# A change to a kernel

A Trainium2 kernel in raw Bass for eight cores. Each change is traced through the code before it is run; then its result is given, and at the end why.

## The inputs

From the reference program:

~~~python
kernel_name = 'mk_seq_preln_d1_jaxref_2048_332231'
def setup_inputs(seed: int = 0):
    np.random.seed(seed)
    _w = jnp.asarray
    def _L0_attn_setup():
        import jax, jax.numpy as jnp
        import numpy as np
        B, S, QD = (2, 4096, 2048)
        H, D = (32, 64)
        INNER = H * D
        key = jax.random.key(seed)
        ks = jax.random.split(key, 6)
        scale = 1.0 / np.sqrt(QD)
        return {'hidden_states': jax.random.normal(ks[0], (B, S, QD), dtype=jnp.float32), 'Wq': jax.random.normal(ks[1], (QD, INNER), dtype=jnp.float32) * scale, 'Wk': jax.random.normal(ks[2], (QD, INNER), dtype=jnp.float32) * scale, 'Wv': jax.random.normal(ks[3], (QD, INNER), dtype=jnp.float32) * scale, 'Wo': jax.random.normal(ks[4], (INNER, QD), dtype=jnp.float32) * (1.0 / np.sqrt(INNER)), 'bo': jax.random.normal(ks[5], (QD,), dtype=jnp.float32) * 0.01}
    _L0_attn_in = _L0_attn_setup()
    def _L0_ffn_setup():
        import jax, jax.numpy as jnp
        import numpy as np
        E, TOP_K, D, H = (8, 2, 2048, 1408)
        B, S = (2, 2048)
        key = jax.random.key(seed)
        ks = jax.random.split(key, 8)
        x = jax.random.normal(ks[0], (B, S, D), dtype=jnp.float32)
        gate_w = jax.random.normal(ks[1], (E, D), dtype=jnp.float32) * (1.0 / np.sqrt(D))
        gate_b = jax.random.normal(ks[2], (E,), dtype=jnp.float32) * 0.01
        bias = jnp.zeros((E,), dtype=jnp.float32)
        w1 = jax.random.normal(ks[3], (E, H, D), dtype=jnp.float32) * (1.0 / np.sqrt(D))
        b1 = jax.random.normal(ks[4], (E, H), dtype=jnp.float32) * 0.01
        w2 = jax.random.normal(ks[5], (E, D, H), dtype=jnp.float32) * (1.0 / np.sqrt(H))
        b2 = jax.random.normal(ks[6], (E, D), dtype=jnp.float32) * 0.01
        return {'x': x, 'gate_w': gate_w, 'gate_b': gate_b, 'bias': bias, 'w1': w1, 'b1': b1, 'w2': w2, 'b2': b2}
    _L0_ffn_in = _L0_ffn_setup()
    _d = {
        "L0_attn_hidden_states": _L0_attn_in["hidden_states"],
        "L0_attn_Wq": _L0_attn_in["Wq"],
        "L0_attn_Wk": _L0_attn_in["Wk"],
        "L0_attn_Wv": _L0_attn_in["Wv"],
        "L0_attn_Wo": _L0_attn_in["Wo"],
        "L0_attn_bo": _L0_attn_in["bo"],
        "L0_ffn_gate_w": _L0_ffn_in["gate_w"],
        "L0_ffn_gate_b": _L0_ffn_in["gate_b"],
        "L0_ffn_bias": _L0_ffn_in["bias"],
        "L0_ffn_w1": _L0_ffn_in["w1"],
        "L0_ffn_b1": _L0_ffn_in["b1"],
        "L0_ffn_w2": _L0_ffn_in["w2"],
        "L0_ffn_b2": _L0_ffn_in["b2"],
    }
    _x0 = _d["L0_attn_hidden_states"]
    _d["L0_attn_hidden_states"] = jax.random.normal(jax.random.fold_in(jax.random.key(seed), 1), (1, 8192, 2048), dtype=_x0.dtype)
    del _x0
    return _d
~~~

## The kernel

This version passes the check below. Parts that the changes do not touch are left out, as marked.

~~~python
import contextlib
import numpy as np
import ml_dtypes
import concourse.bass as bass
import concourse.mybir as mybir
from concourse.bass_utils import run_bass_kernel_spmd
F32 = mybir.dt.float32
BF16 = mybir.dt.bfloat16
I32 = mybir.dt.int32
U32 = mybir.dt.uint32
AF = mybir.ActivationFunctionType
ALU = mybir.AluOpType
AX = mybir.AxisListType
NCORES = 8
TOK = 1024
NTT = TOK // 128
D = 2048
NDT = D // 128
NPAIR = 16
FF = 1408
NHT = 11
NE = 8
KV_TOK = 8192
NKT = KV_TOK // 128
NG = NKT // 4
NB = 2 * NTT + NE - 1
EPS = 1e-5
FC = [(0, 512), (512, 1024), (1024, 1408)]
HG = [(0, 4), (4, 8), (8, 11)]
FAR = 1000000.0
def build_nc():
    nc = bass.Bass("TRN2", target_bir_lowering=False,
                   dynamic_dma_scratch_size=16384)
    def din(name, shape, dt=F32):
        return nc.dram_tensor(name, shape, dt, kind="ExternalInput").ap()
    def dtmp(name, shape, dt=BF16):
        return nc.dram_tensor(name, shape, dt, kind="Internal").ap()
    xr = din("xr", [TOK, D])
    xt = din("xt", [NKT, 128, D])
# ... lines 40 to 53 left out
    out = nc.dram_tensor("out", [TOK, D], F32, kind="ExternalOutput").ap()
# ... lines 55 to 60 left out
    xct = dtmp("xct", [NTT, 128, D])
    xn2 = dtmp("xn2", [TOK, D])
    RW = nc.alloc_sbuf_tensor("RW", [128, 65536], BF16)
    RX = nc.alloc_sbuf_tensor("RX", [128, 16384], BF16)
    RM = nc.alloc_sbuf_tensor("RM", [128, 10272], F32)
    RB = nc.alloc_sbuf_tensor("RB", [128, 1024], F32)
    cb = nc.alloc_sbuf_tensor("cb", [128, 512], BF16)
    cf = nc.alloc_sbuf_tensor("cf", [128, 162], F32)
    gw = nc.alloc_sbuf_tensor("gw", [128, NDT * NE], BF16)
    std = nc.alloc_sbuf_tensor("std", [128, NKT], F32)
    mv = nc.alloc_sbuf_tensor("mv", [128, 2], F32)
    rstd = nc.alloc_sbuf_tensor("rstd", [128, NKT], F32)
    st = nc.alloc_sbuf_tensor("st", [128, 24], F32)
    ve = nc.alloc_sbuf_tensor("ve", [128, 8], F32)
    sd = nc.alloc_sbuf_tensor("sd", [128, 8], F32)
    gbb = nc.alloc_sbuf_tensor("gbb", [128, 16], F32)
    PS = nc.alloc_psum_tensor("PS", [128, 4096], F32)
    def bank(b, n=512):
        return PS[:, 512 * b:512 * b + n]
    def bank16(b):
        return PS[:].bitcast(BF16)[:, 1024 * b:1024 * b + 1024]
# ... lines 82 to 84 left out
    ones = cb[:, 384:512]
# ... lines 86 to 89 left out
    eps_c = cf[:, 146:147]
    teps_c = cf[:, 147:148]
    rm16 = RM[:].bitcast(BF16)
    def wspace(s, n=8192):
        return RW[:, 8192 * s:8192 * s + n]
    def xc_slot(n):
        return RX[:, 2048 * (n % 8):2048 * (n % 8) + 2048]
    def xt_slot(n):
        return RM[:, 2048 * (n % 2):2048 * (n % 2) + 2048]
    def mean_bc(n):
        return RM[:, 4096 + 128 * (n % 2):4096 + 128 * (n % 2) + 128]
    xsum = RM[:, 4352:4480]
    qsum = RM[:, 4480:4608]
    def xpart(k):
        return rm16[:, 9216 + 128 * k:9216 + 128 * k + 128]
    def qpart(k):
        return rm16[:, 9600 + 128 * k:9600 + 128 * k + 128]
    def k_slot(q, t):
        o = 12288 + 512 * (4 * (q % 2) + t)
        return rm16[:, o:o + 512]
    def v_slot(q, t):
        o = 12288 + 4096 + 520 * (4 * (q % 2) + t)
        return rm16[:, o:o + 520]
    v_all = rm16[:, 16384:16384 + 4160]
    thr = RB[:, 0:1024]
    def xcT(dt, c):
        return RW[:, 0:16384].rearrange("p (t k) -> p t k", t=NTT)[
            :, 4 * c:4 * c + 4, 128 * dt:128 * dt + 128]
    def wq_pair(p):
        return RW[:, 16384 + 2048 * p:16384 + 2048 * p + 2048]
    def wo_pair(p):
        o = 49152 + 2048 * p if p < 8 else 16384 + 2048 * (p - 8)
        return RW[:, o:o + 2048]
    def attnT(p):
        return RX[:, 1024 * p:1024 * p + 1024]
    def x1_tile(t):
        if t < 2:
            return RM[:, 2048 * t:2048 * t + 2048]
        rwf = RW[:].bitcast(F32)
        if t < 6:
            return rwf[:, 2048 * (t - 2):2048 * (t - 2) + 2048]
        return rwf[:, 16384 + 2048 * (t - 6):16384 + 2048 * (t - 6) + 2048]
# ... lines 132 to 134 left out
    def qT(p):
        return rm16[:, 16384 + 1024 * (p % 2):16384 + 1024 * (p % 2) + 1024]
    dn = RM[:, 9216:10240]
    def xn2_t(t):
        return rm16[:, 12288 + 2048 * (t % 2):12288 + 2048 * (t % 2) + 2048]
    def xn2T_t(t):
        return rm16[:, 16384 + 2048 * (t % 2):16384 + 2048 * (t % 2) + 2048]
# ... lines 142 to 179 left out
    def xg(b):
        return RX[:, 6144 + 2048 * (b % 2):6144 + 2048 * (b % 2) + 2048]
    def xTb(b):
        return RX[:, 10240 + 2048 * (b % 2):10240 + 2048 * (b % 2) + 2048]
    def ybuf(b):
        return RM[:, 2048 * (b % 2):2048 * (b % 2) + 2048]
    def b1_bc(b):
        o = 8192 if b % 2 == 0 else 17920
        return rm16[:, o:o + FF]
# ... lines 189 to 193 left out
    def sem(name):
        return ctx.enter_context(nc.semaphore(name))
    const_in = sem("const_in")
    gw_in = sem("gw_in")
    bb_cast = sem("bb_cast")
    w_in = [sem("w_in%d" % c) for c in range(8)]
    wq_cast = sem("wq_cast")
    wo_cast = sem("wo_cast")
    we_cast = sem("we_cast")
    xt_in = [sem("xt_in%d" % i) for i in range(2)]
    xct_out = sem("xct_out")
    xct_in = sem("xct_in")
    wq_in = [sem("wq_in%d" % i) for i in range(4)]
    wo_in = [sem("wo_in%d" % i) for i in range(4)]
# ... lines 208 to 220 left out
    act_self = sem("act_self")
    vones = sem("vones")
    xpart_rdy = sem("xpart_rdy")
    qpart_rdy = sem("qpart_rdy")
    sum_mm = sem("sum_mm")
    sub_done = sem("sub_done")
    xc_rdy = sem("xc_rdy")
    sq_done = sem("sq_done")
    sq_red = sem("sq_red")
    rstd_rdy = sem("rstd_rdy")
    proj_mm = sem("proj_mm")
    bank_evac = sem("bank_evac")
    kv_mm = sem("kv_mm")
    kvl_rdy = sem("kvl_rdy")
# ... lines 235 to 270 left out
    yt_done = sem("yt_done")
    y_rdy = sem("y_rdy")
    NI = NG * 32
    sums_before = [(0, None), (1, 0)]
    sums_after = {0: (2, 1), 1: (3, 2), 2: (None, 3),
                  5: (4, None), 11: (5, 4), 18: (6, 5), 24: (7, 6)}
    for g in range(1, NG):
        for j in range(4):
            n = 4 * (g + 1) + j
            if n <= NKT:
                sums_after[32 * g + 8 * j] = (n if n < NKT else None, n - 1)
    sums_at = sorted(sums_after)
    def turn(i):
        return i + len(sums_before) + sum(1 for k in sums_at if k < i)
    mean_use, std_use = {}, {}
    for k, (m, v) in enumerate(sums_before):
        mean_use[m], std_use[v] = k + 1, k + 1
    for i in sums_at:
        m, v = sums_after[i]
        mean_use[m], std_use[v] = turn(i) + 2, turn(i) + 2
    def sync_program(E):
        E.dma_start(out=cb[:], in_=cbf).then_inc(const_in, 16)
        E.dma_start(out=cf[:], in_=cf32).then_inc(const_in, 16)
        E.dma_start(out=gbb[:, 0:NE], in_=gate_b.to_broadcast([128, NE])).then_inc(const_in, 16)
        E.dma_start(out=gbb[:, NE:2 * NE], in_=bias_e.to_broadcast([128, NE])).then_inc(const_in, 16)
        for n in range(NKT):
            if n >= 2:
                if n - 2 < NTT:
                    E.wait_ge(xc_rdy, 2 * (n - 2) + 2)
                    E.dma_start(out=xct[n - 2], in_=xc_slot(n - 2)).then_inc(xct_out, 16)
                E.wait_ge(sq_red, n - 1)
            E.dma_start(out=xt_slot(n), in_=xt[n]).then_inc(xt_in[n % 2], 16)
        last = 32 * (NG - 1)
        E.wait_ge(xct_out, 16 * NTT)
        E.wait_ge(proj_mm, last + 8)
        E.dma_start(out=RW[:, 0:16384].rearrange("p (t k) -> p t k", t=NTT),
                    in_=xct.rearrange("t p k -> p t k")).then_inc(xct_in, 16)
        E.wait_ge(wq_cast, 16 * 4)
        for s in range(4):
            E.wait_ge(proj_mm, last + 4 * (s + 3))
            E.dma_start(out=wspace(2 + s).rearrange("p (a k) -> p a k", a=4),
                        in_=wqb[4 * s:4 * s + 4].rearrange("a p k -> p a k")
                        ).then_inc(wq_in[s], 16)
        E.wait_ge(wo_cast, 16 * 4)
        E.wait_ge(proj_mm, NI)
        for s in range(2):
            E.dma_start(out=wspace(6 + s).rearrange("p (a k) -> p a k", a=4),
                        in_=wob[512 * s:512 * s + 512, :].rearrange("(a p) k -> p a k", p=128)
                        ).then_inc(wo_in[s], 16)
        E.wait_ge(sq_red, NKT)
        E.wait_ge(rstd_rdy, NKT)
        E.dma_start(out=bo_bc, in_=bo.to_broadcast([128, D])).then_inc(bo_in, 16)
        for t in range(2):
            E.dma_start(out=x1_tile(t), in_=xr[128 * t:128 * t + 128, :]).then_inc(x1_in[t], 16)
# ... lines 325 to 333 left out
        E.dma_start(out=w1p[2], in_=w1b[2][0:128, :]).then_inc(we_first[2], 16)
        for t in range(NTT - 1):
            E.wait_ge(ln2_nat, t + 1)
            E.dma_start(out=xn2[128 * t:128 * t + 128, :], in_=xn2_t(t)).then_inc(xn2_out[t % 2], 16)
            E.dma_start(out=out[128 * t:128 * t + 128, :], in_=x1_tile(t)).then_inc(out_head if t < 2 else out_init, 16)
        E.wait_ge(wo_mm, 4 * NTT)
        E.dma_start(out=w1p[0], in_=w1b[0][0:128, :]).then_inc(we_first[0], 16)
        t = NTT - 1
        E.wait_ge(ln2_nat, t + 1)
        E.dma_start(out=xn2[128 * t:128 * t + 128, :], in_=xn2_t(t)).then_inc(xn2_out[t % 2], 16)
        E.dma_start(out=w1p[1], in_=w1b[1][0:128, :]).then_inc(we_first[1], 16)
        E.wait_ge(bb_cast, 32)
        E.wait_ge(xb_rdy, NTT)
        E.dma_start(out=b1_bc(0), in_=b1b[0:1, :].to_broadcast([128, FF])).then_inc(b_first, 16)
        E.dma_start(out=b2_bc, in_=b2b[0:1, :].to_broadcast([128, D])).then_inc(b_first, 16)
        for i in range(3):
            E.dma_start(out=w2p[i], in_=w2b[i][0:128, :]).then_inc(we_first[3 + i], 16)
        E.dma_start(out=out[128 * t:128 * t + 128, :], in_=x1_tile(t)).then_inc(out_init, 16)
# ... lines 352 to 354 left out
    def gpsimd_program(E):
        last_tok = E.to_reg(TOK - 1)
        last_row = E.to_reg(NE * 128 - 1)
        last_exp = E.to_reg(NE - 1)
        E.memset(v_all, 1.0).then_inc(vones, 1)
        for c in range(8):
            w = wk if c % 2 == 0 else wv
            E.dma_start(out=wspace(c), in_=w[c // 2]).then_inc(w_in[c], 16)
        E.dma_start(out=gw[:], in_=gwt).then_inc(gw_in, 16)
        E.dma_start(out=b1b, in_=b1).then_inc(bb_cast, 16)
        E.dma_start(out=b2b, in_=b2).then_inc(bb_cast, 16)
        m = 0
        def pace():
            E.wait_ge(proj_mm, 32 + (15 * m) // 2)
        for s in range(4):
            pace()
            E.dma_start(out=wqb[4 * s:4 * s + 4].rearrange("a p k -> (a p) k"),
                        in_=wq[4 * s:4 * s + 4].rearrange("a p k -> (a p) k")).then_inc(wq_cast, 16)
            m += 1
        for s in range(4):
            pace()
            E.dma_start(out=wob[512 * s:512 * s + 512, :],
                        in_=wo[512 * s:512 * s + 512, :]).then_inc(wo_cast, 16)
            m += 1
        for e in range(NE):
            for c in range(3):
                pace()
                E.dma_start(out=w1b[c][128 * e:128 * e + 128, :], in_=w1[c][e]).then_inc(we_cast, 16)
                m += 1
            for g in range(3):
                pace()
                E.dma_start(out=w2b[g][128 * e:128 * e + 128, :], in_=w2[g][e]).then_inc(we_cast, 16)
                m += 1
        E.wait_ge(bo_in, 16)
        for t in range(NTT):
            E.wait_ge(x1_in[t], 16)
            E.tensor_tensor(x1_tile(t), x1_tile(t), bo_bc, ALU.add).then_inc(xb_rdy, 1)
        E.wait_ge(wo_mm, 4 * NTT)
        E.memset(RX[:, 6144:10240], 0.0).then_inc(xg_zero, 1)
# ... lines 394 to 397 left out
        def gather(b):
            E.indirect_dma_start(
                out=xg(b), out_offset=None, in_=xn2,
                in_offset=bass.IndirectOffsetOnAxis(ap=idx[:, b:b + 1], axis=0),
                bounds_check=last_tok, oob_is_err=False).then_inc(xg_in[b % 2], 16)
        def load(dst, table, ix, b, bound, s):
            E.indirect_dma_start(
                out=dst, out_offset=None, in_=table,
                in_offset=bass.IndirectOffsetOnAxis(ap=ix[:, b:b + 1], axis=0),
                bounds_check=bound, oob_is_err=False).then_inc(s, 16)
        gather(0)
        gather(1)
        E.wait_ge(widx_rdy, 1)
        for b in range(NB):
# ... lines 412 to 433 left out
            E.indirect_dma_start(
                out=out, out_offset=bass.IndirectOffsetOnAxis(ap=idx[:, b:b + 1], axis=0),
                in_=ybuf(b), in_offset=None, bounds_check=last_tok, oob_is_err=False,
                compute_op=ALU.add).then_inc(y_out, 16)
    def vector_program(E):
        done = [0]
        def step(ins):
            ins.then_inc(dve_self, 1)
            done[0] += 1
            E.wait_ge(dve_self, done[0])
        def in_parts(total, part, rdy):
            step(E.tensor_copy(part(0), total))
            step(E.tensor_sub(total, total, part(0)))
            step(E.tensor_copy(part(1), total))
            step(E.tensor_sub(total, total, part(1)))
            E.tensor_copy(part(2), total).then_inc(rdy, 1)
        def sum_x(n):
            E.wait_ge(xt_in[n % 2], 16 * (n // 2 + 1))
            step(E.reduce_sum(xsum, xt_slot(n).rearrange("p (dt k) -> p k dt", dt=NDT), axis=AX.X))
            in_parts(xsum, xpart, xpart_rdy)
        E.wait_ge(const_in, 16 * 4)
        step(E.tensor_add(gbb[:, 0:NE], gbb[:, 0:NE], gbb[:, NE:2 * NE]))
        sum_x(0)
        for n in range(NKT):
            if n >= 1:
                E.wait_ge(bank_evac, std_use[n - 1])
                E.reciprocal(rstd[:, n - 1:n], std[:, n - 1:n]).then_inc(rstd_rdy, 1)
            E.wait_ge(bank_evac, mean_use[n])
            xv = xt_slot(n).rearrange("p (dt k) -> p dt k", dt=NDT)
            E.tensor_tensor(xv, xv, mean_bc(n).unsqueeze(1).to_broadcast([128, NDT, 128]),
                            ALU.subtract).then_inc(sub_done, 1)
            if n + 1 < NKT:
                sum_x(n + 1)
            E.wait_ge(sq_done, 2 * n + 2)
            ins = E.reduce_sum(qsum, xt_slot(n).rearrange("p (dt k) -> p k dt", dt=NDT), axis=AX.X)
            ins.then_inc(sq_red, 1)
            E.wait_ge(sq_red, n + 1)
            in_parts(qsum, qpart, qpart_rdy)
        E.wait_ge(bank_evac, std_use[NKT - 1])
        E.reciprocal(rstd[:, NKT - 1:NKT], std[:, NKT - 1:NKT]).then_inc(rstd_rdy, 1)
        E.wait_ge(kv_mm, 4 * NG)
        for bk in range(6):
            np_ = 3 if bk < 5 else 1
            acc = bank(bk)[:, 0:129 * np_].rearrange("p (a k) -> p a k", k=129)
            mb = bmask.unsqueeze(1).to_broadcast([128, np_, 128])
            E.tensor_tensor(
                kvl[:, 384 * bk:384 * bk + 128 * np_].rearrange("p (a k) -> p a k", k=128),
# ... lines 481 to 485 left out
        for p in range(NPAIR):
            E.wait_ge(att_mm, p + 1)
            E.tensor_tensor(dn, PS[:, 2048:3072], thr, ALU.max).then_inc(den_rdy, 1)
            E.wait_ge(den_inv, p + 1)
            E.tensor_mul(attnT(p), PS[:, 1024:2048], dn).then_inc(att_mul, 1)
        def res_chunk(t, c):
            bk = ((6, 7, 0, 1) if t % 2 == 0 else (2, 3, 4, 5))[c]
            xs = x1_tile(t)[:, 512 * c:512 * c + 512]
            if c == 0:
                E.wait_ge(xb_rdy, t + 1)
            E.wait_ge(wo_mm, 4 * t + c + 1)
            E.tensor_tensor(xs, bank(bk), xs, ALU.add).then_inc(res_add, 1)
            E.wait_ge(res_add, 4 * t + c + 1)
            ins = E.bn_stats(st[:, 6 * c:6 * c + 6], xs)
            if c == 3:
                step(ins)
        def ln2(t):
            step(E.bn_aggr(mv[:, 0:2], st[:, 0:24]))
            E.tensor_scalar_add(ve[:, 4:5], mv[:, 1:2], EPS).then_inc(ln2_ve, 1)
            E.wait_ge(ln2_sd, t + 1)
            if t >= 1:
                E.wait_ge(ln2_nat, t)
            step(E.reciprocal(ve[:, 6:7], sd[:, 4:5]))
            E.scalar_tensor_tensor(ve[:, 7:8], mv[:, 0:1], -1.0, ve[:, 6:7],
                                   ALU.mult, ALU.mult).then_inc(ln2_ab, 1)
        def t2_evac(t):
            a0 = 6 if t % 2 == 0 else 2
            E.wait_ge(t2_mm, 2 * t + 1)
            if t >= 2:
                E.wait_ge(gate_mm, t - 1)
            E.tensor_copy(xn2T_t(t)[:, 0:1024], bank16(a0)).then_inc(t2_dve, 1)
        def choose(t):
            a2 = 0 if t % 2 == 0 else 4
            E.wait_ge(gate_mm, t + 1)
            E.tensor_tensor(scb, bank(a2, NE), gbb[:, 0:NE], ALU.add).then_inc(gate_rd, 1)
            E.wait_ge(gate_rd, t + 1)
            step(E.max(mx, scb))
# ... lines 523 to 528 left out
            E.tensor_tensor(mk[:, 8 * t:8 * t + 8], oh1[:, 8 * t:8 * t + 8],
                            oh2[:, 8 * t:8 * t + 8], ALU.add).then_inc(mk_rdy, 1)
        for t in range(NTT):
            for c in range(4):
# ... lines 533 to 550 left out
        E.tensor_tensor(pos8.rearrange("p (t e) -> p t e", e=NE),
                        bank(0, 64).rearrange("p (t e) -> p t e", e=NE),
                        bslot.unsqueeze(1).to_broadcast([128, NTT, NE]), ALU.add).then_inc(rank_rd, 1)
        E.wait_ge(rank_rd, 1)
        for k, oh in ((0, oh1), (1, oh2)):
# ... lines 556 to 603 left out
        def xT_out(b):
            for h in range(2):
                E.wait_ge(xT_mm, 2 * b + h + 1)
                if b >= 2:
                    E.wait_ge(w1_mm, 3 * (b - 1))
                E.tensor_copy(xTb(b)[:, 1024 * h:1024 * h + 1024], bank16(h)).then_inc(xT_evac, 1)
        xT_out(0)
        for b in range(NB):
            def bias(c):
                a, z = FC[c]
                if c == 0 and b == 0:
                    E.wait_ge(b_first, 32)
                elif c == 0:
                    E.wait_ge(b1_in[b % 2], 16 * ((b + 1) // 2))
                E.wait_ge(w1_mm, 3 * b + c + 1)
                if b >= 1:
                    E.wait_ge(silu_done, 3 * (b - 1) + c + 1)
                E.tensor_tensor(zb[:, a:z], bank(c, z - a), b1_bc(b)[:, a:z],
                                ALU.add).then_inc(zb_done, 1)
            def hT_out(c):
                a, z = FC[c]
                E.wait_ge(hT_mm, 3 * b + c + 1)
                if b >= 1 and c == 0:
                    E.wait_ge(w2_mm, 3 * b)
                o = 512 * (c % 2)
                E.tensor_copy(hT[:, a:z], bank16(3)[:, o:o + z - a]).then_inc(hT_evac, 1)
# ... lines 630 to 644 left out
            for c in range(4):
                E.tensor_tensor(ybuf(b)[:, 512 * c:512 * c + 512], bank(4 + c),
                                b2_bc[:, 512 * c:512 * c + 512], ALU.add).then_inc(yt_done, 1)
    def scalar_program(E):
        done = [0]
        def step(ins):
            ins.then_inc(act_self, 1)
            done[0] += 1
            E.wait_ge(act_self, done[0])
        uses = [0]
        def sums_out(m, v):
            bk = 6 + uses[0] % 2
            uses[0] += 1
            E.wait_ge(sum_mm, sums[0] + 1)
            sums[0] += 1
            if m is not None:
                ins = E.activation(mean_bc(m), bank(bk, 128), AF.Copy, scale=1.0 / D)
            if v is not None:
                ins = E.activation(std[:, v:v + 1], bank(bk)[:, 128:129], AF.Sqrt, bias=eps_c,
                                   scale=1.0 / D)
                if v < NTT:
                    ins = E.activation(thr[:, 128 * v:128 * v + 128], bank(bk)[:, 256:384],
                                       AF.Sqrt, bias=teps_c, scale=1e-12 / D)
            ins.then_inc(bank_evac, 1)
        def centred(n, h):
            if h == 0:
                E.wait_ge(sub_done, n + 1)
                if n == NTT:
                    E.wait_ge(xct_out, 16 * NTT)
            E.copy(xc_slot(n)[:, 1024 * h:1024 * h + 1024],
                   xt_slot(n)[:, 1024 * h:1024 * h + 1024]).then_inc(xc_rdy, 1)
        def squared(n, h):
            E.wait_ge(xc_rdy, 2 * n + 2)
            sl = xt_slot(n)[:, 1024 * h:1024 * h + 1024]
            E.activation(sl, sl, AF.Square).then_inc(sq_done, 1)
        E.wait_ge(const_in, 16 * 4)
        E.wait_ge(vones, 1)
        sums = [0]
        for m, v in sums_before:
            sums_out(m, v)
            for h in range(2):
                centred(m, h)
            for h in range(2):
                squared(m, h)
        for i in range(NI):
            g, c, t = i // 32, (i // 4) % 8, i % 4
            n = 4 * g + t
            q = 4 * g + c // 2
            bk = 6 + uses[0] % 2
            uses[0] += 1
            if c == 0:
                E.wait_ge(rstd_rdy, n + 1)
            E.wait_ge(proj_mm, i + 1)
            if q >= 2:
                E.wait_ge(kv_mm, q - 1)
            if c % 2 == 0:
                E.activation(k_slot(q, t), bank(bk), AF.Relu,
                             scale=rstd[:, n:n + 1]).then_inc(bank_evac, 1)
            else:
                E.activation(v_slot(q, t).rearrange("p (a k) -> p a k", k=130)[:, :, 0:128],
                             bank(bk).rearrange("p (a k) -> p a k", k=128), AF.Identity,
                             scale=rstd[:, n:n + 1]).then_inc(bank_evac, 1)
            if i in sums_after:
                m, v = sums_after[i]
                sums_out(m, v)
                if m is not None and i < 4:
                    for h in range(2):
                        centred(m, h)
                    for h in range(2):
                        squared(m, h)
            for d, part in ((2, centred), (3, centred), (4, squared), (5, squared)):
                m = sums_after[i - d][0] if i - d >= 4 and i - d in sums_after else None
                if m is not None:
                    part(m, d % 2)
        def q_out(p):
            o = 3072 if p % 2 == 0 else 0
            E.wait_ge(q_mm, p + 1)
            if p >= 2:
                E.wait_ge(att_mm, p - 1)
            E.activation(qT(p), PS[:, o:o + 1024], AF.Relu).then_inc(q_evac, 1)
        def invert(p):
            E.wait_ge(den_rdy, p + 1)
            step(E.activation(dn, dn, AF.Ln))
            E.activation(dn, dn, AF.Exp, scale=-1.0).then_inc(den_inv, 1)
        E.wait_ge(kv_mm, 4 * NG)
        q_out(0)
        for p in range(1, NPAIR):
# ... lines 732 to 734 left out
        def ln2(t):
            E.wait_ge(ln2_ve, t + 1)
            E.activation(sd[:, 4:5], ve[:, 4:5], AF.Sqrt).then_inc(ln2_sd, 1)
            E.wait_ge(ln2_ab, t + 1)
            if t >= 2:
                E.wait_ge(xn2_out[t % 2], 16 * (t // 2))
                E.wait_ge(t2_mm, 2 * (t - 1))
            E.activation(xn2_t(t), x1_tile(t), AF.Identity, bias=ve[:, 7:8],
                         scale=ve[:, 6:7]).then_inc(ln2_nat, 1)
        def t2_evac(t):
            a1 = 7 if t % 2 == 0 else 3
            E.wait_ge(t2_mm, 2 * t + 2)
            if t >= 2:
                E.wait_ge(gate_mm, t - 1)
            E.copy(xn2T_t(t)[:, 1024:2048], bank16(a1)).then_inc(t2_act, 1)
# ... lines 750 to 756 left out
        for b in range(NB):
# ... lines 758 to 762 left out
            E.wait_ge(yt_done, 4 * b + 4)
            E.activation(ybuf(b), ybuf(b), AF.Copy, scale=gslot[:, b:b + 1]).then_inc(y_rdy, 1)
    def tensor_program(E):
        E.wait_ge(const_in, 16 * 4)
        pend = [None]
        def kv_products(q):
            j = q % 4
            E.wait_ge(bank_evac, turn(8 * q + 7) + 1)
            for t in range(4):
                for a in range(4):
                    p = 4 * j + a
                    o = 512 * (p // 3) + 129 * (p % 3)
                    ins = E.matmul(PS[:, o:o + 129], k_slot(q, t)[:, 128 * a:128 * a + 128],
                                   v_slot(q, t)[:, 130 * a:130 * a + 129],
                                   start=(q < 4 and t == 0 and p % 3 == 0),
                                   stop=(q >= 4 * NG - 4 and t == 3), skip_group_check=True)
            ins.then_inc(kv_mm, 1)
        uses = [0]
        def sums(m, v):
            bk = 6 + uses[0] % 2
            if uses[0] >= 2:
                E.wait_ge(bank_evac, uses[0] - 1)
            uses[0] += 1
            if m is not None:
                E.wait_ge(xpart_rdy, m + 1)
                for k in range(3):
                    ins = E.matmul(bank(bk, 128), ones, xpart(k), start=(k == 0), stop=(k == 2),
                                   skip_group_check=True)
            if v is not None:
                E.wait_ge(qpart_rdy, v + 1)
                for k in range(3):
                    ins = E.matmul(bank(bk)[:, 128:129], qpart(k), ones[:, 0:1],
                                   start=(m is None and k == 0), stop=(k == 2),
                                   skip_group_check=True)
                if v < NTT:
                    for k in range(3):
                        ins = E.matmul(bank(bk)[:, 256:384], ones, qpart(k), start=False,
                                       stop=(k == 2), skip_group_check=True)
            ins.then_inc(sum_mm, 1)
        for m, v in sums_before:
            sums(m, v)
        for i in range(NI):
            g, c, t = i // 32, (i // 4) % 8, i % 4
            n = 4 * g + t
            if c == 0:
                E.wait_ge(xc_rdy, 2 * n + 2)
            if g == 0 and t == 0:
                E.wait_ge(w_in[c], 16)
            bk = 6 + uses[0] % 2
            if uses[0] >= 2:
                E.wait_ge(bank_evac, uses[0] - 1)
            uses[0] += 1
            for dt in range(NDT):
                ins = E.matmul(bank(bk), xc_slot(n)[:, 128 * dt:128 * dt + 128],
                               wspace(c)[:, 512 * dt:512 * dt + 512],
                               start=(dt == 0), stop=(dt == NDT - 1))
            ins.then_inc(proj_mm, 1)
            if c % 2 == 0 and t == 0 and i > 0:
                kv_products(i // 8 - 1)
            if i in sums_after:
                m, v = sums_after[i]
                sums(m, v)
        kv_products(4 * NG - 1)
        def q_proj(p):
            o = 6 if p % 2 == 0 else 0
            if p == 0:
                E.wait_ge(bank_evac, turn(NI))
                E.wait_ge(xct_in, 16)
            if p == 1:
# ... lines 832 to 860 left out
        def out_proj(t, c):
# ... lines 862 to 864 left out
            if t >= 2:
                E.wait_ge(res_add, 4 * (t - 2) + c + 1)
                if c < 2:
                    E.wait_ge(t2_dve if c == 0 else t2_act, t - 1)
                if c == 2:
                    E.wait_ge(gate_rd, t - 1)
# ... lines 871 to 879 left out
        def transpose2(t):
            a0 = 6 if t % 2 == 0 else 2
            E.wait_ge(ln2_nat, t + 1)
            E.wait_ge(res_add, 4 * t + 2)
            for h in range(2):
                for u in range(8):
                    d0 = 1024 * h + 128 * u
                    ins = E.transpose(bank16(a0 + h)[:, 128 * u:128 * u + 128],
                                      xn2_t(t)[:, d0:d0 + 128], ident)
                ins.then_inc(t2_mm, 1)
        def gate(t):
            a2 = 0 if t % 2 == 0 else 4
            E.wait_ge(t2_dve, t + 1)
            E.wait_ge(t2_act, t + 1)
            E.wait_ge(res_add, 4 * t + 3)
            if t == 0:
                E.wait_ge(gw_in, 16)
            for dt in range(NDT):
                ins = E.matmul(bank(a2, NE), xn2T_t(t)[:, 128 * dt:128 * dt + 128],
                               gw[:, 8 * dt:8 * dt + 8], start=(dt == 0), stop=(dt == NDT - 1))
            ins.then_inc(gate_mm, 1)
# ... lines 901 to 911 left out
        E.matmul(bank(0, 64), ltri, mk, start=True, stop=False, skip_group_check=True)
# ... lines 913 to 953 left out
            def h_turn(c):
                a, z = FC[c]
                E.wait_ge(silu_done, 3 * b + c + 1)
                if b >= 1 or c >= 1:
                    E.wait_ge(hT_evac, 3 * b + c)
                o = 512 * (c % 2)
                for u in range((z - a) // 128):
                    ins = E.transpose(bank16(3)[:, o + 128 * u:o + 128 * u + 128],
                                      hrow[:, a + 128 * u:a + 128 * u + 128], ident)
                ins.then_inc(hT_mm, 1)
# ... lines 964 to 992 left out
        def _(E):
            sync_program(E)
        @block.gpsimd
        def _(E):
            gpsimd_program(E)
        @block.vector
        def _(E):
            vector_program(E)
        @block.scalar
        def _(E):
            scalar_program(E)
        @block.tensor
        def _(E):
            tensor_program(E)
    return nc
_NC_CACHE = []
# ... lines 1009 to 1011 left out
    def f32(a):
        return np.asarray(a, dtype=np.float32)
    def flat(a):
        return np.ascontiguousarray(a)
    x = f32(L0_attn_hidden_states).reshape(KV_TOK, D)
    def by_chunk(w):
        return flat(w.reshape(NDT, 128, 4, 512).transpose(2, 1, 0, 3).reshape(4, 128, NDT * 512))
# ... lines 1019 to 1064 left out
~~~

## The check

Each version is built for the chip and then run in the instruction-level simulator with its race detector on. The run must end, and the outputs must be finite and agree with the reference within bounds. A version can fail by a data race, a semaphore race, a deadlock, NaN or inf, wrong values, a read of memory that it has not written, or a refusal by the build. The simulator fills memory that was never written with NaN and refuses most reads of bytes that still belong to an earlier tile.

## Change 1, to the kernel above

~~~diff
--- before.py
+++ after.py
@@ -95,15 +95,20 @@
     def xc_slot(n):
         return RX[:, 2048 * (n % 8):2048 * (n % 8) + 2048]
     def xt_slot(n):
+        if 2 <= n < 6:
+            return RW[:].bitcast(F32)[:, 24576 + 2048 * (n - 2):24576 + 2048 * (n - 2) + 2048]
         return RM[:, 2048 * (n % 2):2048 * (n % 2) + 2048]
     def mean_bc(n):
         return RM[:, 4096 + 128 * (n % 2):4096 + 128 * (n % 2) + 128]
     xsum = RM[:, 4352:4480]
     qsum = RM[:, 4480:4608]
-    def xpart(k):
-        return rm16[:, 9216 + 128 * k:9216 + 128 * k + 128]
-    def qpart(k):
-        return rm16[:, 9600 + 128 * k:9600 + 128 * k + 128]
+    xhalf = RM[:, 5376:5888]
+    def xpart(n, k):
+        o = 9216 + 384 * (n % 2) + 128 * k
+        return rm16[:, o:o + 128]
+    def qpart(n, k):
+        o = 9984 + 384 * (n % 2) + 128 * k
+        return rm16[:, o:o + 128]
     def k_slot(q, t):
         o = 12288 + 512 * (4 * (q % 2) + t)
         return rm16[:, o:o + 512]
@@ -201,6 +206,7 @@
     wo_cast = sem("wo_cast")
     we_cast = sem("we_cast")
     xt_in = [sem("xt_in%d" % i) for i in range(2)]
+    xt_first = [sem("xt_first%d" % i) for i in range(4)]
     xct_out = sem("xct_out")
     xct_in = sem("xct_in")
     wq_in = [sem("wq_in%d" % i) for i in range(4)]
@@ -222,7 +228,11 @@
     vones = sem("vones")
     xpart_rdy = sem("xpart_rdy")
     qpart_rdy = sem("qpart_rdy")
-    sum_mm = sem("sum_mm")
+    mean_mm = sem("mean_mm")
+    dev_mm = sem("dev_mm")
+    mean_rdy = sem("mean_rdy")
+    std_rdy = sem("std_rdy")
+    pool_self = sem("pool_self")
     sub_done = sem("sub_done")
     xc_rdy = sem("xc_rdy")
     sq_done = sem("sq_done")
@@ -271,35 +281,66 @@
     yt_done = sem("yt_done")
     y_rdy = sem("y_rdy")
     NI = NG * 32
-    sums_before = [(0, None), (1, 0)]
-    sums_after = {0: (2, 1), 1: (3, 2), 2: (None, 3),
-                  5: (4, None), 11: (5, 4), 18: (6, 5), 24: (7, 6)}
-    for g in range(1, NG):
+    FIRST = 8
+    PASSES = []
+    for j in range(4):
+        if j == 0:
+            PASSES += [(0, 0, 0), (0, 4, 1), (1, 0, 0), (1, 4, 1)]
+        else:
+            PASSES += [(2 * j, 0, 2 * j), (2 * j + 1, 0, 2 * j),
+                       (2 * j, 4, 2 * j + 1), (2 * j + 1, 4, 2 * j + 1)]
+    for g in range(2, NG):
+        PASSES += [(c, 4 * g, 4 * g + c // 2) for c in range(8)]
+    def place_of(i):
+        c, n0, q = PASSES[i // 4]
+        return c, n0 + i % 4, q
+    v_end = {}
+    for k, (c, n0, q) in enumerate(PASSES):
+        if c % 2 == 1:
+            v_end[q] = 4 * k + 3
+    sums_after = {48: (8, None), 50: (9, None), 58: (None, 8), 60: (10, 9), 64: (11, 10),
+                  67: (None, 11), 70: (12, None), 76: (13, 12), 82: (14, 13), 88: (15, 14)}
+    for g in range(3, NG):
         for j in range(4):
             n = 4 * (g + 1) + j
             if n <= NKT:
                 sums_after[32 * g + 8 * j] = (n if n < NKT else None, n - 1)
     sums_at = sorted(sums_after)
     def turn(i):
-        return i + len(sums_before) + sum(1 for k in sums_at if k < i)
+        return i + sum(1 for k in sums_at if k < i)
     mean_use, std_use = {}, {}
-    for k, (m, v) in enumerate(sums_before):
-        mean_use[m], std_use[v] = k + 1, k + 1
+    centred_at, squared_at = {}, {}
     for i in sums_at:
         m, v = sums_after[i]
         mean_use[m], std_use[v] = turn(i) + 2, turn(i) + 2
+        if m is not None:
+            at = {8: (52, 53, 54, 55), 9: (54, 55, 56, 57), 10: (61, 62, 63, 64),
+                  11: (65, 65, 66, 66)}.get(m, (i + 2, i + 3, i + 4, i + 5))
+            for h in range(2):
+                centred_at.setdefault(at[h], []).append((m, h))
+                squared_at.setdefault(at[2 + h], []).append((m, h))
+    def xt_wait(E, n):
+        if 2 <= n < 6:
+            E.wait_ge(xt_first[n - 2], 16)
+        else:
+            E.wait_ge(xt_in[n % 2], 16 if n < 2 else 16 * (n // 2 - 1))
     def sync_program(E):
         E.dma_start(out=cb[:], in_=cbf).then_inc(const_in, 16)
         E.dma_start(out=cf[:], in_=cf32).then_inc(const_in, 16)
         E.dma_start(out=gbb[:, 0:NE], in_=gate_b.to_broadcast([128, NE])).then_inc(const_in, 16)
         E.dma_start(out=gbb[:, NE:2 * NE], in_=bias_e.to_broadcast([128, NE])).then_inc(const_in, 16)
-        for n in range(NKT):
-            if n >= 2:
-                if n - 2 < NTT:
-                    E.wait_ge(xc_rdy, 2 * (n - 2) + 2)
-                    E.dma_start(out=xct[n - 2], in_=xc_slot(n - 2)).then_inc(xct_out, 16)
-                E.wait_ge(sq_red, n - 1)
+        for n in range(2):
             E.dma_start(out=xt_slot(n), in_=xt[n]).then_inc(xt_in[n % 2], 16)
+        E.wait_ge(w_in[0], 16)
+        for n in range(2, 6):
+            E.dma_start(out=xt_slot(n), in_=xt[n]).then_inc(xt_first[n - 2], 16)
+        for n in range(6, NKT):
+            E.wait_ge(sq_red, n - 5 if n < 8 else n - 1)
+            E.dma_start(out=xt_slot(n), in_=xt[n]).then_inc(xt_in[n % 2], 16)
+            if n == FIRST + 1:
+                for k in range(NTT):
+                    E.wait_ge(xc_rdy, 2 * k + 2)
+                    E.dma_start(out=xct[k], in_=xc_slot(k)).then_inc(xct_out, 16)
         last = 32 * (NG - 1)
         E.wait_ge(xct_out, 16 * NTT)
         E.wait_ge(proj_mm, last + 8)
@@ -356,35 +397,60 @@
         last_tok = E.to_reg(TOK - 1)
         last_row = E.to_reg(NE * 128 - 1)
         last_exp = E.to_reg(NE - 1)
-        E.memset(v_all, 1.0).then_inc(vones, 1)
-        for c in range(8):
+        done = [0]
+        def step(ins):
+            ins.then_inc(pool_self, 1)
+            done[0] += 1
+            E.wait_ge(pool_self, done[0])
+        def load_chunk(c):
             w = wk if c % 2 == 0 else wv
             E.dma_start(out=wspace(c), in_=w[c // 2]).then_inc(w_in[c], 16)
+        def sum_squares(n):
+            E.wait_ge(sq_done, 2 * n + 2)
+            sq = xt_slot(n)
+            for k in (1024, 512, 256):
+                step(E.tensor_tensor(sq[:, 0:k], sq[:, 0:k], sq[:, k:2 * k], ALU.add))
+            E.tensor_tensor(qsum, sq[:, 0:128], sq[:, 128:256], ALU.add).then_inc(sq_red, 1)
+            E.wait_ge(sq_red, n + 1)
+            if n >= 2:
+                E.wait_ge(dev_mm, n - 1)
+            step(E.tensor_copy(qpart(n, 0), qsum))
+            step(E.tensor_tensor(qsum, qsum, qpart(n, 0), ALU.subtract))
+            step(E.tensor_copy(qpart(n, 1), qsum))
+            step(E.tensor_tensor(qsum, qsum, qpart(n, 1), ALU.subtract))
+            E.tensor_copy(qpart(n, 2), qsum).then_inc(qpart_rdy, 1)
+            E.wait_ge(qpart_rdy, n + 1)
+        load_chunk(0)
+        E.memset(v_all, 1.0).then_inc(vones, 1)
+        sum_squares(0)
+        for n in range(1, FIRST):
+            sum_squares(n)
+            if n >= 6:
+                E.wait_ge(sq_red, 4 if n == 6 else 6)
+            load_chunk(n)
         E.dma_start(out=gw[:], in_=gwt).then_inc(gw_in, 16)
         E.dma_start(out=b1b, in_=b1).then_inc(bb_cast, 16)
         E.dma_start(out=b2b, in_=b2).then_inc(bb_cast, 16)
-        m = 0
-        def pace():
-            E.wait_ge(proj_mm, 32 + (15 * m) // 2)
+        n = FIRST
         for s in range(4):
-            pace()
+            sum_squares(n)
+            n += 1
             E.dma_start(out=wqb[4 * s:4 * s + 4].rearrange("a p k -> (a p) k"),
                         in_=wq[4 * s:4 * s + 4].rearrange("a p k -> (a p) k")).then_inc(wq_cast, 16)
-            m += 1
         for s in range(4):
-            pace()
+            sum_squares(n)
+            n += 1
             E.dma_start(out=wob[512 * s:512 * s + 512, :],
                         in_=wo[512 * s:512 * s + 512, :]).then_inc(wo_cast, 16)
-            m += 1
         for e in range(NE):
             for c in range(3):
-                pace()
+                sum_squares(n)
+                n += 1
                 E.dma_start(out=w1b[c][128 * e:128 * e + 128, :], in_=w1[c][e]).then_inc(we_cast, 16)
-                m += 1
             for g in range(3):
-                pace()
+                sum_squares(n)
+                n += 1
                 E.dma_start(out=w2b[g][128 * e:128 * e + 128, :], in_=w2[g][e]).then_inc(we_cast, 16)
-                m += 1
         E.wait_ge(bo_in, 16)
         for t in range(NTT):
             E.wait_ge(x1_in[t], 16)
@@ -441,36 +507,52 @@
             ins.then_inc(dve_self, 1)
             done[0] += 1
             E.wait_ge(dve_self, done[0])
-        def in_parts(total, part, rdy):
-            step(E.tensor_copy(part(0), total))
-            step(E.tensor_sub(total, total, part(0)))
-            step(E.tensor_copy(part(1), total))
-            step(E.tensor_sub(total, total, part(1)))
-            E.tensor_copy(part(2), total).then_inc(rdy, 1)
         def sum_x(n):
-            E.wait_ge(xt_in[n % 2], 16 * (n // 2 + 1))
-            step(E.reduce_sum(xsum, xt_slot(n).rearrange("p (dt k) -> p k dt", dt=NDT), axis=AX.X))
-            in_parts(xsum, xpart, xpart_rdy)
+            xt_wait(E, n)
+            x4 = xt_slot(n)
+            step(E.tensor_tensor(xhalf, x4[:, 0:512], x4[:, 512:1024], ALU.add))
+            step(E.tensor_tensor(xhalf, xhalf, x4[:, 1024:1536], ALU.add))
+            step(E.tensor_tensor(xhalf, xhalf, x4[:, 1536:2048], ALU.add))
+            step(E.tensor_tensor(xhalf[:, 0:256], xhalf[:, 0:256], xhalf[:, 256:512], ALU.add))
+            step(E.tensor_tensor(xsum, xhalf[:, 0:128], xhalf[:, 128:256], ALU.add))
+            step(E.tensor_copy(xpart(n, 0), xsum))
+            step(E.tensor_sub(xsum, xsum, xpart(n, 0)))
+            step(E.tensor_copy(xpart(n, 1), xsum))
+            step(E.tensor_sub(xsum, xsum, xpart(n, 1)))
+            E.tensor_copy(xpart(n, 2), xsum).then_inc(xpart_rdy, 1)
+            E.wait_ge(xpart_rdy, n + 1)
+        def subtract(n):
+            xv = xt_slot(n).rearrange("p (dt k) -> p dt k", dt=NDT)
+            E.tensor_tensor(xv, xv, mean_bc(n).unsqueeze(1).to_broadcast([128, NDT, 128]),
+                            ALU.subtract).then_inc(sub_done, 1)
+        def invert_std(n):
+            E.reciprocal(rstd[:, n:n + 1], std[:, n:n + 1]).then_inc(rstd_rdy, 1)
         E.wait_ge(const_in, 16 * 4)
         step(E.tensor_add(gbb[:, 0:NE], gbb[:, 0:NE], gbb[:, NE:2 * NE]))
         sum_x(0)
-        for n in range(NKT):
-            if n >= 1:
-                E.wait_ge(bank_evac, std_use[n - 1])
-                E.reciprocal(rstd[:, n - 1:n], std[:, n - 1:n]).then_inc(rstd_rdy, 1)
-            E.wait_ge(bank_evac, mean_use[n])
-            xv = xt_slot(n).rearrange("p (dt k) -> p dt k", dt=NDT)
-            E.tensor_tensor(xv, xv, mean_bc(n).unsqueeze(1).to_broadcast([128, NDT, 128]),
-                            ALU.subtract).then_inc(sub_done, 1)
-            if n + 1 < NKT:
-                sum_x(n + 1)
-            E.wait_ge(sq_done, 2 * n + 2)
-            ins = E.reduce_sum(qsum, xt_slot(n).rearrange("p (dt k) -> p k dt", dt=NDT), axis=AX.X)
-            ins.then_inc(sq_red, 1)
-            E.wait_ge(sq_red, n + 1)
-            in_parts(qsum, qpart, qpart_rdy)
-        E.wait_ge(bank_evac, std_use[NKT - 1])
-        E.reciprocal(rstd[:, NKT - 1:NKT], std[:, NKT - 1:NKT]).then_inc(rstd_rdy, 1)
+        sum_x(1)
+        for n in range(FIRST):
+            E.wait_ge(mean_rdy, n + 1)
+            subtract(n)
+            if n >= 2:
+                E.wait_ge(std_rdy, n - 1)
+                invert_std(n - 2)
+            if n + 2 < FIRST:
+                sum_x(n + 2)
+        for n in range(FIRST - 2, FIRST):
+            E.wait_ge(std_rdy, n + 1)
+            invert_std(n)
+        sum_x(FIRST)
+        for i in sums_at:
+            m, v = sums_after[i]
+            if v is not None:
+                E.wait_ge(bank_evac, std_use[v])
+                invert_std(v)
+            if m is not None:
+                E.wait_ge(bank_evac, mean_use[m])
+                subtract(m)
+                if m + 1 < NKT:
+                    sum_x(m + 1)
         E.wait_ge(kv_mm, 4 * NG)
         for bk in range(6):
             np_ = 3 if bk < 5 else 1
@@ -652,19 +734,28 @@
             done[0] += 1
             E.wait_ge(act_self, done[0])
         uses = [0]
+        def mean_out(n):
+            E.wait_ge(mean_mm, n + 1)
+            if n >= 2:
+                E.wait_ge(sub_done, n - 1)
+            E.activation(mean_bc(n), bank(n % 3, 128), AF.Copy, scale=1.0 / D).then_inc(mean_rdy, 1)
+        def dev_out(n):
+            E.wait_ge(dev_mm, n + 1)
+            bk = 3 + n % 3
+            E.activation(std[:, n:n + 1], bank(bk, 1), AF.Sqrt, bias=eps_c, scale=1.0 / D)
+            E.activation(thr[:, 128 * n:128 * n + 128], bank(bk)[:, 128:256], AF.Sqrt,
+                         bias=teps_c, scale=1e-12 / D).then_inc(std_rdy, 1)
         def sums_out(m, v):
             bk = 6 + uses[0] % 2
             uses[0] += 1
-            E.wait_ge(sum_mm, sums[0] + 1)
-            sums[0] += 1
+            if v is not None:
+                E.wait_ge(dev_mm, v + 1)
             if m is not None:
+                E.wait_ge(mean_mm, m + 1)
                 ins = E.activation(mean_bc(m), bank(bk, 128), AF.Copy, scale=1.0 / D)
             if v is not None:
                 ins = E.activation(std[:, v:v + 1], bank(bk)[:, 128:129], AF.Sqrt, bias=eps_c,
                                    scale=1.0 / D)
-                if v < NTT:
-                    ins = E.activation(thr[:, 128 * v:128 * v + 128], bank(bk)[:, 256:384],
-                                       AF.Sqrt, bias=teps_c, scale=1e-12 / D)
             ins.then_inc(bank_evac, 1)
         def centred(n, h):
             if h == 0:
@@ -679,17 +770,8 @@
             E.activation(sl, sl, AF.Square).then_inc(sq_done, 1)
         E.wait_ge(const_in, 16 * 4)
         E.wait_ge(vones, 1)
-        sums = [0]
-        for m, v in sums_before:
-            sums_out(m, v)
-            for h in range(2):
-                centred(m, h)
-            for h in range(2):
-                squared(m, h)
-        for i in range(NI):
-            g, c, t = i // 32, (i // 4) % 8, i % 4
-            n = 4 * g + t
-            q = 4 * g + c // 2
+        def project_out(i):
+            c, n, q = place_of(i)
             bk = 6 + uses[0] % 2
             uses[0] += 1
             if c == 0:
@@ -698,24 +780,35 @@
             if q >= 2:
                 E.wait_ge(kv_mm, q - 1)
             if c % 2 == 0:
-                E.activation(k_slot(q, t), bank(bk), AF.Relu,
+                E.activation(k_slot(q, n % 4), bank(bk), AF.Relu,
                              scale=rstd[:, n:n + 1]).then_inc(bank_evac, 1)
             else:
-                E.activation(v_slot(q, t).rearrange("p (a k) -> p a k", k=130)[:, :, 0:128],
+                E.activation(v_slot(q, n % 4).rearrange("p (a k) -> p a k", k=130)[:, :, 0:128],
                              bank(bk).rearrange("p (a k) -> p a k", k=128), AF.Identity,
                              scale=rstd[:, n:n + 1]).then_inc(bank_evac, 1)
+        mean_out(0)
+        mean_out(1)
+        for n in range(FIRST):
+            for h in range(2):
+                centred(n, h)
+            for h in range(2):
+                squared(n, h)
+            if n >= 1:
+                dev_out(n - 1)
+                project_out(n - 1)
+            if n + 2 < FIRST:
+                mean_out(n + 2)
+        dev_out(FIRST - 1)
+        project_out(FIRST - 1)
+        for i in range(FIRST, NI):
+            project_out(i)
             if i in sums_after:
                 m, v = sums_after[i]
                 sums_out(m, v)
-                if m is not None and i < 4:
-                    for h in range(2):
-                        centred(m, h)
-                    for h in range(2):
-                        squared(m, h)
-            for d, part in ((2, centred), (3, centred), (4, squared), (5, squared)):
-                m = sums_after[i - d][0] if i - d >= 4 and i - d in sums_after else None
-                if m is not None:
-                    part(m, d % 2)
+            for m, h in centred_at.get(i, ()):
+                centred(m, h)
+            for m, h in squared_at.get(i, ()):
+                squared(m, h)
         def q_out(p):
             o = 3072 if p % 2 == 0 else 0
             E.wait_ge(q_mm, p + 1)
@@ -766,47 +859,66 @@
         E.wait_ge(const_in, 16 * 4)
         pend = [None]
         def kv_products(q):
-            j = q % 4
-            E.wait_ge(bank_evac, turn(8 * q + 7) + 1)
+            j = q // 2 if q < 8 else q % 4
+            if q == 0:
+                E.wait_ge(mean_rdy, FIRST)
+                E.wait_ge(std_rdy, FIRST)
+            E.wait_ge(bank_evac, turn(v_end[q]) + 1)
             for t in range(4):
                 for a in range(4):
                     p = 4 * j + a
                     o = 512 * (p // 3) + 129 * (p % 3)
                     ins = E.matmul(PS[:, o:o + 129], k_slot(q, t)[:, 128 * a:128 * a + 128],
                                    v_slot(q, t)[:, 130 * a:130 * a + 129],
-                                   start=(q < 4 and t == 0 and p % 3 == 0),
+                                   start=(q < 8 and q % 2 == 0 and t == 0 and p % 3 == 0),
                                    stop=(q >= 4 * NG - 4 and t == 3), skip_group_check=True)
             ins.then_inc(kv_mm, 1)
         uses = [0]
+        def mean_first(n):
+            E.wait_ge(xpart_rdy, n + 1)
+            if n >= 3:
+                E.wait_ge(mean_rdy, n - 2)
+            for k in range(3):
+                ins = E.matmul(bank(n % 3, 128), ones, xpart(n, k), start=(k == 0), stop=(k == 2))
+            ins.then_inc(mean_mm, 1)
+        def dev_first(n):
+            E.wait_ge(qpart_rdy, n + 1)
+            if n >= 3:
+                E.wait_ge(std_rdy, n - 2)
+            bk = 3 + n % 3
+            for k in range(3):
+                E.matmul(bank(bk, 1), qpart(n, k), ones[:, 0:1], start=(k == 0), stop=(k == 2),
+                         skip_group_check=True)
+            for k in range(3):
+                ins = E.matmul(bank(bk)[:, 128:256], ones, qpart(n, k), start=False, stop=(k == 2),
+                               skip_group_check=True)
+            ins.then_inc(dev_mm, 1)
         def sums(m, v):
             bk = 6 + uses[0] % 2
-            if uses[0] >= 2:
-                E.wait_ge(bank_evac, uses[0] - 1)
+            E.wait_ge(bank_evac, uses[0] - 1)
             uses[0] += 1
             if m is not None:
                 E.wait_ge(xpart_rdy, m + 1)
                 for k in range(3):
-                    ins = E.matmul(bank(bk, 128), ones, xpart(k), start=(k == 0), stop=(k == 2),
+                    ins = E.matmul(bank(bk, 128), ones, xpart(m, k), start=(k == 0), stop=(k == 2),
                                    skip_group_check=True)
+                ins.then_inc(mean_mm, 1)
             if v is not None:
                 E.wait_ge(qpart_rdy, v + 1)
                 for k in range(3):
-                    ins = E.matmul(bank(bk)[:, 128:129], qpart(k), ones[:, 0:1],
+                    ins = E.matmul(bank(bk)[:, 128:129], qpart(v, k), ones[:, 0:1],
                                    start=(m is None and k == 0), stop=(k == 2),
                                    skip_group_check=True)
-                if v < NTT:
-                    for k in range(3):
-                        ins = E.matmul(bank(bk)[:, 256:384], ones, qpart(k), start=False,
-                                       stop=(k == 2), skip_group_check=True)
-            ins.then_inc(sum_mm, 1)
-        for m, v in sums_before:
-            sums(m, v)
+                ins.then_inc(dev_mm, 1)
+        mean_first(0)
+        mean_first(1)
         for i in range(NI):
-            g, c, t = i // 32, (i // 4) % 8, i % 4
-            n = 4 * g + t
+            c, n, q = place_of(i)
+            if 2 <= i < FIRST + 2:
+                dev_first(i - 2)
             if c == 0:
                 E.wait_ge(xc_rdy, 2 * n + 2)
-            if g == 0 and t == 0:
+            if i < 64 and n == 0:
                 E.wait_ge(w_in[c], 16)
             bk = 6 + uses[0] % 2
             if uses[0] >= 2:
@@ -817,8 +929,10 @@
                                wspace(c)[:, 512 * dt:512 * dt + 512],
                                start=(dt == 0), stop=(dt == NDT - 1))
             ins.then_inc(proj_mm, 1)
-            if c % 2 == 0 and t == 0 and i > 0:
-                kv_products(i // 8 - 1)
+            if i + 2 < FIRST:
+                mean_first(i + 2)
+            if i % 4 == 0 and i > 0 and PASSES[i // 4 - 1][0] % 2 == 1:
+                kv_products(PASSES[i // 4 - 1][2])
             if i in sums_after:
                 m, v = sums_after[i]
                 sums(m, v)
~~~

### Trace

**Step 1. The hunks in order.**
- `xt_slot`: tiles 2 to 5 move to RW, fp32 columns 24576 to 32767. `xhalf` is new, and `xpart`/`qpart` become double by parity.
- Semaphores: `xt_first[0..3]`, `mean_mm`, `dev_mm`, `mean_rdy`, `std_rdy` and `pool_self` are added; `sum_mm` goes.
- Schedule: `PASSES`, `place_of`, `v_end`, a new `sums_after`, `turn`, `centred_at`, `squared_at` and `xt_wait`.
- Sync: tiles 2 to 5 are loaded early, and `xct` stores move after the load of tile 9.
- GpSimd: sums of squares and their three parts move here, interleaved with weight loads; `pace` goes.
- Vector: sums by halving, with new loops for the first 8 tiles and then over `sums_at`.
- Scalar: `mean_out`, `dev_out`, `project_out` and a new loop order.
- Tensor: `mean_first` (banks 0 to 2), `dev_first` (banks 3 to 5), changed `sums`, `kv_products` and projection order.

**Step 2. Space.** In bf16 columns of RM, `xpart` covers 9216 to 9983, `qpart` 9984 to 10751 and `xhalf` 10752 to 11775. `k_slot` starts at 12288, so none overlap.

The RW tiles are bf16 49152 to 65535, which are `wspace(6)` and `wspace(7)`. Does a weight load overwrite a live tile? `load_chunk(6)` follows `sum_squares(6)`, whose `E.wait_ge(sq_red, n + 1)` is 7, so tiles 2 and 3 are finished. `load_chunk(7)` follows the wait for 8. These lines close it.

**Step 3. Tile load counts.** `xt_in[0]` receives tiles 0, 6, 8, ... `xt_wait` asks 16 for n=0, 16*(3-1)=32 for n=6 and 48 for n=8. All agree. Sync loads 6 after `sq_red` 1 (tile 0 reduced), 7 after 2, 8 after 7 and 9 after 8. Each is the previous user of the same RM slot.

**Step 4. First eight tiles: can the engines wait in a ring?** Take the middle trip n=2 on ScalarE. `centred(2)` needs `sub_done` 3, which needs `mean_rdy` 3, given by `mean_out(2)` at the end of trip 0. `dev_out(1)` needs `dev_mm` 2, from `dev_first(1)` at TensorE i=3.

TensorE reaches i=3 after i=2, which needs `xc_rdy` 6 (just given), `bank_evac` 1 (`project_out(0)` in trip 1) and `mean_first(4)`. That last needs `xpart_rdy` 5. VectorE trip 2 supplies it after `std_rdy` 1, already given.

Then `project_out(1)` needs `rstd_rdy` 2: VectorE trip 3 needs `mean_rdy` 4, from the end of ScalarE trip 1, and `std_rdy` 2. The ring is open.

After the last trip: `dev_out(7)` needs `dev_first(7)` at i=9, and i=8 needs `bank_evac` 7, which `project_out(6)` gave. `project_out(7)` gets `rstd_rdy` 8 from the two trailing `invert_std`. This part proceeds.

**Step 5. PSUM sharing.** `mean_first(3)` reuses bank 0 after `mean_rdy` 1; `dev_first(3)` reuses bank 3 after `std_rdy` 1. Does `kv_products(0)` block before `dev_first(7)`? `PASSES[1]` is (0,4,1), so i=8 makes no call. `PASSES[2]` is (1,0,0), so the call comes at i=12, after i=9. Its waits for `mean_rdy` 8 and `std_rdy` 8 free banks 0 to 5.

Starts fall at q=0 (p=0, 3), q=2 (p=6), q=4 (p=9) and q=6 (p=12, 15). Pairs 4 and 5 first write at q=2, in bank 1 whose bits p=3 cleared; by the Trainium skill's page "PSUM — Partial Sum Buffer", a later matmul without the first flag overwrites where the bit is clear. The accumulation is sound.

**Step 6. Parts.** `sum_x(n+2)` rewrites the parity slot after `mean_rdy` n+1, hence after the matmuls that read it. `sum_squares(n)` waits for `dev_mm` n-1, which counts tile n-2. GpSimd waits after each dependent operation through `pool_self`, `sq_red` or `qpart_rdy`, as the skill's "GPSIMD Engine Reference" requires only for reads across cores. No PSUM operand was given to it.

**Step 7. Slots of `xc` on wrap.** Slot 0 is last read by tile 0 at i=52 (`PASSES[13]` = (7,0,6)). `centred(8,0)` runs after `project_out(52)`, which waited for `proj_mm` 53. Tile 9 is written at 54 and 55, after slot 1's last read at 53. Tiles 10 and 11 come later than 54 and 55. No overwrite.

**Step 8. Does each first projection have its scale in time?** Sixteen entries of `PASSES` precede g=2, so i=64 to 67 are c=0 with n=8, 9, 10, 11. `project_out` keeps the unchanged pair `if c == 0:` and `E.wait_ge(rstd_rdy, n + 1)`.
- i=64 asks 9; v=8 is at `sums_after[58]`. Served.
- i=65 asks 10; v=9 is at 60. Served.
- i=66 asks 11; v=10 is at 64, after `project_out(64)` and before 66. Served.
- i=67 asks 12; v=11 is at `67: (None, 11)`.

The ScalarE loop body is `project_out(i)` and only then `if i in sums_after:` ... `sums_out(m, v)`. So at i=67 the wait for `rstd_rdy` 12 stands before the `sums_out(None, 11)` that writes `std[:, 11:12]`.

**Step 9. Could another increment satisfy it?** `rstd_rdy` is incremented only by `invert_std`, once per tile. The twelfth is `invert_std(11)`, behind `E.wait_ge(bank_evac, std_use[v])`.

`turn(67)` is 67 plus the keys 48, 50, 58, 60 and 64, giving 72; `std_use[11]` is 74. `bank_evac` is incremented once per `project_out` or `sums_out` from i=0: before `project_out(67)` it stands at 72, that call makes 73 and `sums_out(None, 11)` makes 74.

Thus ScalarE at 72 waits for `rstd_rdy` 12 while VectorE waits for `bank_evac` 74, with `rstd_rdy` at 11. TensorE can compute i=67, but `sums(None, 11)` reuses the bank only after `bank_evac` 72, and its result changes neither count. The cycle holds on every schedule.

**Step 10. Remaining places.** For g of 3 and more, v=4g+3 is at i=32g while its projection is at 32g+3, so the ring would not recur. Tiles 12 to 14 have their sums at 76, 82 and 88, and tile 15 at 96, well before i=96 to 99 needs each in turn (15 at 99). Only tile 11 is late. `centred(11)` at i=65 serves TensorE's `xc_rdy` 24 at i=67.

**Step 11. Weighing.** The left-out lines of `scalar_program` lie after this loop and cannot break the cycle. Buffer moves and early banks closed on printed waits. The forecast is a hang at i=67, between ScalarE's wait for `rstd_rdy` 12 and VectorE's wait for `bank_evac` 74, certain on every schedule and with no earlier fault found.

Verdict before the run: it deadlocks (chance of passing: 3 in 100).

### Result

The version deadlocked.

~~~text
DeadlockException: Deadlock detected!
simulate(): machine quiescent with 5 timeline(s) still parked — deadlock:
  Core 0: ACT waits for PE, PE waits for PL, PL waits for ACT.
  Core 0: ACT is stuck at I-5215 (EventSemaphore, just before kernel.py:755): dev_mm (Sem168) is 10 and must be >= 11. PE I-9018 (Matmult, kernel.py:909) would add 1, but comes 3 instructions after I-9015, where PE is stuck; 53 more instructions would add to it.
  Core 0: PE is stuck at I-9015 (EventSemaphore, just before kernel.py:909): qpart_rdy (Sem166) is 10 and must be >= 11. PL I-499 (TensorCopy, kernel.py:421) would add 1, but comes 18 instructions after I-481, where PL is stuck; 53 more instructions would add to it.
  Core 0: PL is stuck at I-481 (EventSemaphore, just before kernel.py:412): sq_done (Sem174) is 21 and must be >= 22. ACT I-5220 (Activation, kernel.py:770) would add 1, but comes 5 instructions after I-5215, where ACT is stuck; 106 more instructions would add to it.
  Core 0: DVE is stuck at I-2404 (EventSemaphore, just before kernel.py:529): bank_evac (Sem178) is 69 and must be >= 70. ACT I-5218 (Activation, kernel.py:757) would add 1, but comes 3 instructions after I-5215, where ACT is stuck; 501 more instructions would add to it.
  Core 0: SP is stuck at I-85 (EventSemaphore, just before kernel.py:339): sq_red (Sem175) is 10 and must be >= 11. PL I-488 (TensorTensor, kernel.py:413) would add 1, but comes 7 instructions after I-481, where PL is stuck; 53 more instructions would add to it.
~~~

## Trying a fix

ACT waits for `dev_mm` 11, PE for `qpart_rdy` 11, PL for `sq_done` 22. At i=64 the entry `64: (11, 10)` makes `sums_out(11, 10)` need tile 10's deviation. The table for `centred_at` and `squared_at` puts `squared(10, 1)`, the 22nd increment, in that trip too, and the loop body runs it after `sums_out`. So ACT waits for its own later instruction through PE and PL; DVE's wait for 70 and SP's for `sq_red` 11 follow. Step 8 passed this entry. The ring it found at `67: (None, 11)` is a second one. A repair must finish each tile's squares in an earlier trip than its deviation, and give that deviation before `project_out` needs the scale. The changed schedule can supply both; tiles 10 and 11 start earlier, at 58 and 60.

~~~diff
--- before.py
+++ after.py
@@ -299,6 +299,6 @@
         if c % 2 == 1:
             v_end[q] = 4 * k + 3
-    sums_after = {48: (8, None), 50: (9, None), 58: (None, 8), 60: (10, 9), 64: (11, 10),
-                  67: (None, 11), 70: (12, None), 76: (13, 12), 82: (14, 13), 88: (15, 14)}
+    sums_after = {48: (8, None), 50: (9, None), 58: (10, 8), 60: (11, 9), 64: (None, 10),
+                  66: (None, 11), 70: (12, None), 76: (13, 12), 82: (14, 13), 88: (15, 14)}
     for g in range(3, NG):
         for j in range(4):
@@ -315,6 +315,6 @@
         mean_use[m], std_use[v] = turn(i) + 2, turn(i) + 2
         if m is not None:
-            at = {8: (52, 53, 54, 55), 9: (54, 55, 56, 57), 10: (61, 62, 63, 64),
-                  11: (65, 65, 66, 66)}.get(m, (i + 2, i + 3, i + 4, i + 5))
+            at = {8: (52, 53, 54, 55), 9: (54, 55, 56, 57)}.get(
+                m, (i + 2, i + 3, i + 4, i + 5))
             for h in range(2):
                 centred_at.setdefault(at[h], []).append((m, h))
~~~

Squares of tiles 10 and 11 now end at 63 and 65, before their deviations at 64 and 66, which precede projections 66 and 67. Loads of tiles 10, 11 and 12 need squares from 55, 57 and 63, so VectorE's sums can proceed. Slots 2 and 3 of `xc` are free after 54 and 55. Turns and evacuations are still derived from the keys. The risk is a later fault in parts the first run never reached. Chance of passing: 85 in 100.

The patched version passed the check.

The patch cures the fault by order in the schedule; the passing run confirms the pair of hunks, neither tested alone, and it was not run on a chip. No check is loosened and the early-tile design stays. "A repair must finish each tile's squares in an earlier trip than its deviation" is too strong: at i=64, running the `squared_at` loop before `sums_out` would open that ring in the same trip (not run). The entry at 67 would still have to move. In the patch tile 11's mean shares tile 9's deviation turn instead of tile 10's.

## Why change 1 failed

The rule is that a wait must not need, through any chain of engines, an instruction that its own engine issues later; it comes from the code and the message. The earlier kernel kept it: from tile 4 on the squares came 4 and 5 places after the mean, with the deviation at least 6 after; for tiles 0 to 3 the squares followed the mean directly, before the next `sums_out`.

A second place broke the same rule in the printed code: in the loop over i, where `project_out(i)` stands before `sums_out`, a tile's deviation has to come out in a trip before the one whose `project_out` first needs its scale. The earlier kernel had tile 3's at i=2 and tile 7's at i=32, ahead of i=3 and i=35.

On a chip the failing version would hang as well (not run): the Trainium skill's page "Debugging Trainium Hangs" lists unsatisfiable semaphore waits as a cause.

The trace in hindsight. The outcome was reached by a wrong cause: the run stops at i=64, before the cycle at i=67 that step 9 decided on. Step 8, "i=66 asks 11; v=10 is at 64": `sums_out(11, 10)` never completes. Step 9, "TensorE can compute i=67": it is parked in the sums after projection 64. Step 10, "Only tile 11 is late": tile 10's last square comes after the `sums_out` that needs it, so its scale never arrives. Step 11, "no earlier fault found": i=64 is earlier. The i=67 counts (72 and 74) recount correctly and that cycle stands in the printed code, but no run reached it; the patched version removes it with `66: (None, 11)`. No step rested on left-out lines.

To carry over. When a hand-written schedule table places work inside one engine's loop, check for each entry that every instruction of that engine which feeds its wait, through other engines, is issued earlier on it, including work given the same index but placed lower in the loop body.
